# A change to a kernel

A Trainium2 kernel in raw Bass. Each change is traced through the code before it is run; then its result is given, and at the end why.

## The inputs

From the reference program:

~~~python
kernel_name = 'mk_seq_postln_d1_jaxref_r8_6f9bcb'
~~~

The reference program's inputs, by name, type and shape:

~~~text
L0_attn_x: float32 [4, 512, 256]
L0_attn_A_log: float32 [256, 16]
L0_attn_D: float32 [256]
L0_attn_W_x: float32 [96, 256]
L0_attn_W_dt: float32 [256, 64]
L0_attn_b_dt: float32 [256]
L0_ffn_router_w: float32 [256, 8]
L0_ffn_w1: float32 [8, 256, 1024]
L0_ffn_w2: float32 [8, 512, 256]
L0_ffn_w_gate: float32 [256, 1024]
L0_ffn_w_up: float32 [256, 1024]
L0_ffn_w_down: float32 [1024, 256]
~~~

## The kernel

This version passes the check below. Parts that the changes do not touch are left out, as marked.

~~~python
from contextlib import ExitStack
import numpy as np
import concourse.bass as bass
from concourse import mybir
P = 128
NB = 4
L = 512
T = NB * L
D = 256
DT = D // P
NS = 16
GC = P // NS
NG = D // GC
NQ = NG // 4
R = 64
XR = R + 2 * NS
TT = L // P
E = 8
INTER = 512
SI = 1024
NI = SI // P
NBLK = (2 * T) // P + E - 1
REGION = T + P
NLIST = E * REGION + P
ROW = D + 2
TRASH = T
EPS = 1e-5
# ... lines 28 to 31 left out
ACT = mybir.ActivationFunctionType
ALU = mybir.AluOpType
AX = mybir.AxisListType.X
ds = bass.ds
PREP = ["dp", "z0", "z1", "B", "C"]
FIRST_QUAD = ["x0", "x1", "x2", "x3"]
RING = 3
TURN = ["turn0", "turn1"]
GATES = [f"{w}{i}" for i in range(NI) for w in "gu"]
BANK = {"down0": 0, "dp": 1, "z0": 2, "z1": 1, "down1": 0, "turn0": 2, "turn1": 1, "back0": 1, "back1": 2,
        "logits": 0, "C": 1, "x0": 0, "x1": 2, "x2": 0, "x3": 2, "g0": 2, "u0": 0, "tokens": 1, "g1": 2, "u1": 0, "g2": 1, "u2": 2, "ranks": 0,
        "g3": 1, "u3": 2, "g4": 0, "u4": 1, "g5": 2, "u5": 0, "g6": 1, "u6": 2, "g7": 0, "u7": 1}
NWORK = 7
NRAW = 4
LATE = ["down0.2", "down0.3", "down0", "down1"] + [f"down1.{k}" for k in range(4)]
TENSOR_AT = {0: ["down0.2", "dp"], 1: ["down0.3", "z0"], 2: ["z1"], 3: ["turn0", "turn1"], 4: ["down1.0"],
# ... lines 48 to 51 left out
SCALAR_AT = {2: ["dp"], 3: ["z0"], 4: ["z1"], 5: ["log"], 7: ["turn0", "turn1"], 9: ["back0", "back1"], 11: ["twin"],
             12: ["logits"], 14: ["g0", "C"], 16: ["g1"], 18: ["g2"], 19: ["ex"], 20: ["g3"], 22: ["g4"], 24: ["g5"],
             26: ["g6"], 28: ["g7"]}
VECTOR_AT = {3: ["down0"], 4: ["turn0", "turn1"], 7: ["delta"], 8: ["dx"], 9: ["down1"], 10: ["back0", "back1"],
             14: ["tokens", "first"], 15: ["u0", "second"], 17: ["u1"], 18: ["ranks"], 19: ["u2", "ex"], 20: ["rows"],
             21: ["u3"], 23: ["u4"], 25: ["u5"], 27: ["u6"], 29: ["u7"]}
POOL_AT = {5: ["rstd"], 16: ["g0"], 17: ["tok"], 20: ["g2"], 21: ["scatter0"], 22: ["scatter1"], 23: ["scatter2"],
# ... lines 59 to 63 left out
SHARED_ACT = {22: 0, 24: 1, 26: 2, 28: 3}
SHARED_DVE = {23: 0, 25: 1, 27: 2, 29: 3}
LAST_QUAD_AT = 2
Y1_AT, Y0_AT = 2, 22
RT_STEPS = 21
PREP_STEPS = PREP + ["log", "delta", "dx"]
def side_steps(tables, b, n):
    for name in tables[min(b, 1)].get(n, ()):
        m = b + (1 if name in PREP_STEPS else -2 if name in LATE else -1)
        if 0 <= m < NB:
            yield m, name
LAST, REST = NB - 1, NB - 2
AFTER = ([(REST, "down0.2"), (LAST, "quad"), (REST, "down0.3"), (LAST, "turn0"), (LAST, "turn1")]
# ... lines 77 to 81 left out
DVE_GATED = (0, 1, 2, 3, 5, 7)
def count_uses():
    held, uses = [0] * NWORK, {}
    def use(m, name, k):
        held[k] += 1
        uses[m, name] = (k, held[k])
# ... lines 88 to 90 left out
    for b in range(NB):
        for n in range(NG):
            for m, name in side_steps((TENSOR_0, TENSOR_AT), b, n):
                name, _, piece = name.partition(".")
                if piece in ("", "0") and name in BANK:
                    use(m, name, BANK[name])
    k = 1
    for m, name in AFTER:
        name, _, piece = name.partition(".")
        if name != "quad" and piece in ("", "0"):
            use(m, name, k)
            k = (k + 1) % NWORK
    return uses, held
USES, HELD = count_uses()
SCAN_ACT, SETUP_ACT, SCAN_DVE, SETUP_DVE = 3, 7, 5, 9
PACK = [("wp", DT * XR), ("bcsel", 2 * P), ("bdt", DT), ("dpar", DT), ("alog", NG), ("ysel", 4 * 32),
        ("ident", P), ("rw", DT * E), ("rev", E), ("region", E), ("expert", E), ("block", NBLK)]
COL = {}
for _name, _n in PACK:
    COL[_name] = (sum(n for _, n in COL.values()) if COL else 0, _n)
NPACK = sum(n for _, n in PACK)
def program(nc, A, out):
    acc_d = nc.dram_tensor("acc_rows", [T + P, D], F32).ap()
    dd_d = nc.dram_tensor("delta_rows", [NB, 2, DT, 4, GC, 4, L], F32).ap()
    slot_d = nc.dram_tensor("slots", [NLIST, ROW], F32).ap()
    with ExitStack() as ctx:
        top = [(nc.sbuf_base + 63) // 64 * 64]
        def at(name, shape, dt=F32, offset=None):
            size = int(np.prod(shape[1:])) * (2 if dt == BF16 else 4)
            if offset is None:
                offset = top[0]
                top[0] += (size + 31) // 32 * 32
            return nc.alloc_sbuf_tensor_at(name, shape, dt, offset=offset)
        def sem(name):
            return ctx.enter_context(nc.semaphore(name))
        pk = at("pack", [P, NPACK])
        def col(name, rows=P):
            o, n = COL[name]
            return pk[0:rows, o:o + n]
        ident = col("ident")
        rev, region = col("rev"), col("region")
# ... lines 132 to 158 left out
        cnti = at("cnti", [1, 2, E], I32)
        pads = at("pads", [1, E], I32)
        btw_offset = top[0]
        btw = at("btw", [1, NBLK, E], F32, btw_offset)
        btc = at("btc", [1, 8, NBLK], F32, btw_offset + 1248)
        info = at("info", [1, 2, NBLK], I32, btw_offset + 2496)
        lgt = at("lgt", [2 * E, L], F32, btw_offset)
        top[0] = btw_offset + 2816
        rT_offset = top[0]
        rT = at("rT", [P, DT, L])
        xhi = at("xhi", [P, DT, L], F32R)
        xlo = at("xlo", [P, DT, L], F32R)
        xe_offset = top[0]
        xe = at("xe", [P, 2, TT, ROW])
        wd = at("wd", [P, NI, D])
        th_offset = top[0]
        th = at("th", [P, 2, L])
        gh = at("gh", [P, 2, L])
        act_offset = top[0]
        act = at("act", [P, NI, L])
        wg_hi = at("wg_hi", [P, 2, DT, SI], F32R)
        wg_lo = at("wg_lo", [P, 2, DT, SI], F32R)
        lower_raw = at("lower_raw", [P, 2, P], F32, th_offset)
        wg_raw = at("wg_raw", [P, 2, DT, SI], F32, act_offset)
        epoch = top[0]
        KB = 1024
        wide = [[at(f"wide_delta{k}", [P, 4, L], F32, epoch + 8 * k * KB) for k in range(RING)],
                [at(f"wide_dx{k}", [P, 4, L], F32, epoch + o * KB) for k, o in enumerate((32, 48, 64))]]
        h = at("h", [P, 4, L], F32, epoch + 24 * KB)
        rel = at("rel", [P, DT, L], F32, epoch + 56 * KB)
        lnt = at("lnt", [P, DT, L], F32, epoch + 60 * KB)
        rel_0 = at("rel_0", [P, DT, L], F32, epoch + 8 * KB)
        sel = at("sel", [P, 4, P], F32, epoch + 12 * KB)
        bb = at("bb", [P, L], F32, epoch + 14 * KB)
        hc = at("hc", [P, 8, L], F32, epoch + 72 * KB)
        xT = at("xT", [P, DT, T], F32, epoch + 88 * KB)
        cc = at("cc", [P, 2, L], F32, epoch + 104 * KB)
        top[0] = epoch + 112 * KB
        dps = at("dps", [XR, L])
        aneg = at("aneg", [P, NG])
        dp1 = at("dp1", [P, DT])
        end_scan = top[0]
        assert end_scan <= nc.sbuf_usable_end, (end_scan, nc.sbuf_usable_end)
        w1_bytes = 2 * DT * 2 * INTER * 4
        w1_offset = epoch - E // 2 * w1_bytes
        assert w1_offset == th_offset - NI * D * 4
        w1 = at("w1", [P, E, 2, DT, 2 * INTER], F32R, w1_offset)
        w2 = at("w2", [P, E, INTER // P, D], F32, epoch + 64 * KB)
        w1_raw = at("w1_raw", [P, NRAW, 2 * INTER], F32, epoch + 96 * KB)
        sg = at("sg", [P, 2, INTER], F32, epoch + 96 * KB)
        ab = at("ab", [P, 2, INTER], F32, epoch + 100 * KB)
        xb = at("xb", [P, 4, D], F32, rT_offset)
        xbT = at("xbT", [P, 2, 2, DT, P], F32R, rT_offset + 4 * KB)
        aT = at("aT", [P, 2, INTER], F32, rT_offset + 8 * KB)
        ob = at("ob", [P, 2, D], F32, xe_offset)
        top[0] = w1_offset
        fin = at("fin", [P, NB, TT, D])
        fin_o = at("fin_o", [P, NB, TT, D])
        fin_bn = at("fin_bn", [P, NB * TT, 6])
        fin_mv = at("fin_mv", [P, NB * TT, 2])
        fin_ve = at("fin_ve", [P, NB * TT])
        fin_rs = at("fin_rs", [P, NB * TT])
        fin_nb = at("fin_nb", [P, NB * TT])
        fin_half = at("fin_half", [P, NB * TT])
        assert top[0] <= w1_offset + E * w1_bytes
        bank = [ctx.enter_context(nc.psum_tensor(f"bank{k}", [P, L], F32)) for k in range(8)]
        da, b_p, yp, work = bank[0:3], bank[3], bank[4], bank[5:8]
        shared_banks = [*work, *da, b_p]
        gate_p, up_p = [bank[0], bank[2]], [bank[1], bank[3]]
        xt_p, at_p, out_p = bank[4], bank[5], bank[6:8]
        packed = sem("packed")
        x_in = sem("x_in")
        shared_in = sem("shared_in")
        down_in = sem("down_in")
        tok_in = sem("tok_in")
        lower_in = sem("lower_in")
        sel_in = sem("sel_in")
        twin_ready = sem("twin_ready")
        tok_ready = sem("tok_ready")
        const_ready = sem("const_ready")
        dconst = sem("dconst")
        full = [sem(f"work_full{k}") for k in range(NWORK)]
        drained = [sem(f"work_drained{k}") for k in range(NWORK)]
        z_exp = sem("z_exp")
        z_log = sem("z_log")
        delta_ready = sem("delta_ready")
        dx_ready = sem("dx_ready")
        kept = [sem("delta_kept"), sem("dx_kept")]
        wide_in = [[sem(f"wide_{w}_in{k}") for k in range(RING)] for w in ("delta", "dx")]
        first = {n: sem(f"first_{n}") for n in ("exp", "log", "delta", "dx")}
        first_kept = sem("first_dx_kept")
        expanded = sem("expanded")
        b_ready = sem("b_ready")
        bb_ready = sem("bb_ready")
        decay_ready = sem("decay_ready")
        bx_ready = sem("bx_ready")
        scanned = sem("scanned")
        hc_ready = sem("hc_ready")
        y_quads = sem("y_quads")
        y_taken = sem("y_taken")
        stats = sem("stats")
        bn_step = sem("bn_step")
        rs_step = sem("rs_step")
        rstd_ready = sem("rstd_ready")
        xhi_ready = sem("xhi_ready")
        picked = sem("picked")
        ex_ready = sem("ex_ready")
        rt_step = sem("rt_step")
        ent_ready = sem("ent_ready")
        scattered = sem("scattered")
        gated_ready = [sem("gated_even_ready"), sem("gated_odd_ready")]
        sums_out = sem("sums_out")
        info_ready = sem("info_ready")
        pads_ready = sem("pads_ready")
        raw_in = [sem(f"raw_in{k}") for k in range(NRAW)]
        early_in = [sem(f"early_in{e}") for e in range(E // 2)]
        hi_split = sem("hi_split")
        lo_split = sem("lo_split")
        w2_in = sem("w2_in")
        list_in = [sem(f"list_in{k}") for k in range(8)]
        rows_in = [sem(f"rows_in{k}") for k in range(4)]
        xt_full = sem("xt_full")
        xb_hi_ready = sem("xb_hi_ready")
        xbT_ready = sem("xbT_ready")
        gate_full = sem("gate_full")
        up_full = sem("up_full")
# ... lines 285 to 300 left out
        def xn_of(k):
            return xe[:, k, :, 0:D]
        def rel_of(m):
            return rel if m else rel_0
        def filled(eng, m, name):
            k, u = USES[m, name]
            eng.wait_ge(full[k], u)
            return shared_banks[k]
        def drain_of(eng, m, name):
            k, u = USES[m, name]
            eng.wait_ge(drained[k], u)
        def drained_by(instr, m, name):
            instr.then_inc(drained[USES[m, name][0]], 1)
        def wide_is_in(eng, what, k):
            eng.wait_ge(wide_in[what][k % RING], 16 * ((k - (NQ, 1)[what]) // RING + 1))
        def kept_with(m):
            return 64 * DT * m, 64 * (1 + DT * m)
        def alone(eng):
            eng.sem_inc(passed, 1)
        def blocks(eng, step):
            rounds = (NBLK - 5) // 4 - 1
            for c in range(4):
                step(0, c)
            for i in range(rounds):
                for c in range(4, 8):
                    step(i, c)
            for c in range(4 * rounds + 4, NBLK):
                step(0, c)
        @block.tensor
        def _(pe):
            def fill(m, name):
                k, u = USES[m, name]
                if u > 1:
                    pe.wait_ge(drained[k], u - 1)
                elif k == 6:
                    pe.wait_ge(bx_ready, NG * NB)
                elif k >= 3:
                    pe.wait_ge(scanned, NG * NB)
                return shared_banks[k]
            def filled_by(mm, m, name):
                mm.then_inc(full[USES[m, name][0]], 1)
            def prep(m, name):
                if name == "dp":
                    pe.wait_ge(x_in, 16 * (m + 1))
                    w = fill(m, name)
                    for k in range(DT):
                        mm = nc.tensor.matmul(w[0:XR, :], col("wp")[:, k * XR:(k + 1) * XR],
                                              xT[:, k, m * L:(m + 1) * L], start=(k == 0), stop=(k == DT - 1))
                elif name in ("z0", "z1"):
                    w = fill(m, name)
                    dt = int(name[1])
                    if dt == 0:
                        drain_of(pe, m, "dp")
                    mm = nc.tensor.matmul(w[:, :], col("bcsel")[0:R, dt * P:(dt + 1) * P], dps[0:R, :], start=True, stop=True)
                elif name == "B":
                    drain_of(pe, m, "dp")
                    if m > 0:
                        pe.wait_ge(bx_ready, NG * m)
                    nc.tensor.matmul(b_p[:, :], col("bcsel")[R:XR, 0:P], dps[R:XR, :], start=True,
                                     stop=True).then_inc(b_ready, 1)
                    return
                else:
                    w = fill(m, name)
                    mm = nc.tensor.matmul(w[:, :], col("bcsel")[R:XR, P:2 * P], dps[R:XR, :], start=True, stop=True)
                filled_by(mm, m, name)
            def sum_quad(b, k):
                pe.wait_ge(hc_ready, NG * b + 4 * k + 4)
                if k % 4 == 0 and b + k > 0:
                    pe.wait_ge(y_taken, DT * b + k // 4)
                for q in range(4):
                    mm = nc.tensor.matmul(yp[32 * q:32 * q + 32, :], col("ysel")[:, (k % 4) * 32:(k % 4) * 32 + 32],
                                          hc[:, (4 * k + q) % 8, :], start=(k % 4 == 0), stop=(k % 4 == 3))
                mm.then_inc(y_quads, 1)
            def post(m, name):
                if name in ("turn0", "turn1"):
# ... lines 376 to 379 left out
                    for t in range(2):
                        for dt in range(DT):
                            mm = nc.tensor.transpose(w[:, t * D + dt * P:t * D + (dt + 1) * P],
                                                     rT[:, dt, (2 * i + t) * P:(2 * i + t + 1) * P], ident)
                    filled_by(mm, m, name)
                elif name in ("back0", "back1"):
                    dt = int(name[4])
                    if dt == 0:
                        drain_of(pe, m, "turn1")
                    w = fill(m, name)
                    for t in range(TT):
                        mm = nc.tensor.transpose(w[:, t * P:(t + 1) * P], xe[:, 0, t, dt * P:(dt + 1) * P], ident)
                    filled_by(mm, m, name)
                elif name == "logits":
                    drain_of(pe, m, "back1")
                    w = fill(m, name)
                    terms = [(x, k) for x in (xhi, xlo) for k in range(DT)]
                    for i, (x, k) in enumerate(terms):
                        mm = nc.tensor.matmul(w[0:2 * E, :], rw[:, k, :, :].rearrange("p s e -> p (s e)"), x[:, k, :],
                                              start=(i == 0), stop=(i == len(terms) - 1))
                    filled_by(mm, m, name)
                elif name == "tokens":
                    drain_of(pe, m, "logits")
                    w = fill(m, name)
                    for t in range(TT):
                        mm = nc.tensor.transpose(w[:, t * 2 * E:(t + 1) * 2 * E], lgt[:, t * P:(t + 1) * P],
                                                 ident[0:2 * E, 0:2 * E])
                    filled_by(mm, m, name)
                elif name == "ranks":
                    pe.wait_ge(picked, m + 1)
                    w = fill(m, name)
                    flat = oh_b[:, :, :].rearrange("p t e -> p (t e)")
                    nc.tensor.matmul(w[:, 0:TT * E], lower[:, 0, :], flat, start=True, stop=True)
                    mm = nc.tensor.matmul(w[:, TT * E:2 * TT * E], lower[:, 1, :], flat, start=True, stop=True)
                    filled_by(mm, m, name)
                elif name[0] in "gu":
                    i, side = int(name[1:]), "gu".index(name[0])
                    w = fill(m, name)
                    terms = [(a, x, k) for a, x in ((wg_hi, xhi), (wg_hi, xlo), (wg_lo, xhi)) for k in range(DT)]
                    for t, (a, x, k) in enumerate(terms):
                        mm = nc.tensor.matmul(w[:, :], a[:, side, k, i * P:(i + 1) * P], x[:, k, :],
                                              start=(t == 0), stop=(t == len(terms) - 1))
                    filled_by(mm, m, name)
                else:
                    name, piece = name.split(".")
                    i, piece = int(name[4]), int(piece)
                    w = shared_banks[USES[m, name][0]] if piece else fill(m, name)
                    t = piece // 2
                    for k in range(piece % 2 * NI // 2, (piece % 2 + 1) * NI // 2):
                        if i == 0 and t == 0:
                            pe.wait_ge(gated_ready[k % 2], NI // 2 * m + k // 2 + 1)
                        mm = nc.tensor.matmul(w[:, t * D:(t + 1) * D],
                                              act[:, k, (2 * i + t) * P:(2 * i + t + 1) * P], wd[:, k, :],
                                              start=(k == 0), stop=(k == NI - 1))
                    if piece == 3:
                        filled_by(mm, m, name)
            def spread(dst, n, rows):
                dt, k, q = n // 16, n // 4 % 4, n % 4
                r = slice(32 * q, 32 * q + 32)
                return nc.tensor.matmul(dst[:, :], sel[r, k, :], rows[r, dt, :], start=True, stop=True)
            def expand(n):
                if n % 16 == 0:
                    pe.wait_ge((first["delta"], delta_ready)[n // 16], 1)
                if n >= 3:
                    pe.wait_ge(scanned, n - 2)
                spread(da[n % 3], n, rel_0).then_inc(expanded, 1)
            pe.wait_ge(packed, 16)
            for name in PREP:
                prep(0, name)
            pe.wait_ge(const_ready, SCAN_ACT)
            pe.wait_ge(sel_in, 16)
            expand(0)
            pe.wait_ge(first["dx"], 1)
            for q in range(4):
                w = fill(0, f"x{q}")
                filled_by(spread(w, q, lnt), 0, f"x{q}")
                if q < 2:
                    expand(q + 1)
            for b in range(NB):
                if b == 1:
                    pe.wait_ge(const_ready, SETUP_ACT)
                    pe.wait_ge(dconst, SETUP_DVE)
                    pe.wait_ge(down_in, 16)
                for n in range(NG):
                    if b == 0 and n > 2:
                        expand(n)
                    if n % 4 == 3 and n > 3:
                        sum_quad(b, n // 4 - 1)
                    if n == LAST_QUAD_AT and b > 0:
                        sum_quad(b - 1, NQ - 1)
                    for m, name in side_steps((TENSOR_0, TENSOR_AT), b, n):
                        (prep if name in PREP else post)(m, name)
            w1_flat = w1[:, :, :, :, :].rearrange("p e s k n -> p (e s k n)")
            w2_flat = w2[:, :, :, :].rearrange("p e k n -> p (e k n)")
            def turn_rows(i):
                pe.wait_ge(rows_in[i % 4], 16 * (i // 4 + 1))
                if i >= 1:
                    pe.wait_ge(xbT_ready, i)
                for dt in range(DT):
                    mm = nc.tensor.transpose(xt_p[:, dt * P:(dt + 1) * P], xb[:, i % 4, dt * P:(dt + 1) * P], ident)
                mm.then_inc(xt_full, 1)
            def up(i):
                expert = pe.value_load(info[0:1, 0, i:i + 1], min_val=0, max_val=E - 1)
                base = pe.snap((E - 1) * (2 * DT * 2 * INTER) - expert * (2 * DT * 2 * INTER))
                pe.wait_ge(lo_split, pe.snap(expert * DT + DT))
                alone(pe)
                pe.wait_ge(xbT_ready, i + 1)
                if i >= 2:
                    pe.wait_ge(ab_ready, i - 1)
                else:
                    for k in (3 + 2 * i, 4 + 2 * i):
                        pe.wait_ge(drained[k], HELD[k])
                for half, (dst, done) in enumerate(((gate_p, gate_full), (up_p, up_full))):
                    terms = [(k, x, w) for k in range(DT) for x, w in ((0, 0), (0, 1), (1, 0))]
                    for t, (k, x, w) in enumerate(terms):
                        mm = nc.tensor.matmul(dst[i % 2][:, :], xbT[:, i % 2, x, k, :],
                                              w1_flat[:, ds(base + ((w * DT + k) * 2 + half) * INTER, INTER)],
                                              start=(t == 0), stop=(t == len(terms) - 1))
                    mm.then_inc(done, 1)
            def turn_act(i):
                pe.wait_ge(ab_ready, i + 1)
                if i >= 1:
                    pe.wait_ge(aT_ready, i)
                for k in range(INTER // P):
                    mm = nc.tensor.transpose(at_p[:, k * P:(k + 1) * P], ab[:, i % 2, k * P:(k + 1) * P], ident)
                mm.then_inc(at_full, 1)
            def down(i):
                expert = pe.value_load(info[0:1, 0, i:i + 1], min_val=0, max_val=E - 1)
                base = pe.snap(expert * (INTER // P * D))
                pe.wait_ge(aT_ready, i + 1)
                if i >= 2:
                    pe.wait_ge(ob_ready, i - 1)
                for k in range(INTER // P):
                    mm = nc.tensor.matmul(out_p[i % 2][:, 0:D], aT[:, i % 2, k * P:(k + 1) * P],
                                          w2_flat[:, ds(base + k * D, D)], start=(k == 0), stop=(k == INTER // P - 1))
                mm.then_inc(out_full, 1)
            for m, name in AFTER:
                if name == "quad":
                    sum_quad(m, NQ - 1)
                elif (m, name) == (LAST, "down1.3"):
                    turn_rows(0)
                    post(m, name)
# ... lines 522 to 536 left out
        def _(se):
            act_ = nc.scalar.activation
            def prep(m, name):
                if name == "dp":
                    w = filled(se, m, name)
                    drained_by(act_(dps[:, :], w[0:XR, :], ACT.Copy), m, name)
                elif name in ("z0", "z1"):
                    dt = int(name[1])
                    if m > 0:
                        for k in range(2):
                            if kept_with(m - 1)[k]:
                                se.wait_ge(kept[k], kept_with(m - 1)[k])
                    w = filled(se, m, name)
                    rel = rel_of(m)
                    bias = col("bdt")[:, dt:dt + 1]
                    act_(lnt[:, dt, :], w[:, :], ACT.Abs, bias=bias)
                    drained_by(act_(rel[:, dt, :], w[:, :], ACT.Relu, bias=bias), m, name)
                elif name == "log":
                    drain_of(se, m, "z1")
                    act_(lnt[:, :, :], lnt[:, :, :], ACT.Exp, scale=-1.0).then_inc(z_exp, 1)
                    se.wait_ge(z_exp, m + 1)
                    act_(lnt[:, :, :], lnt[:, :, :], ACT.Ln, bias=1.0).then_inc(z_log, 1)
                else:
                    w = filled(se, m, name)
                    if m >= 2:
                        se.wait_ge(hc_ready, NG * (m - 1))
                    drained_by(act_(cc[:, m % 2, :], w[:, :], ACT.Copy), m, name)
            def post(m, name):
                if name in ("turn0", "turn1"):
# ... lines 566 to 570 left out
                    for t in range(2):
                        a = act_(xe[:, 0, 2 * i + t, 0:D], w[:, t * D:(t + 1) * D], ACT.Identity,
                                 bias=nbias[:, 2 * i + t:2 * i + t + 1], scale=rstd[:, 2 * i + t:2 * i + t + 1])
                    drained_by(a, m, name)
                elif name == "twin":
                    drain_of(se, m, "turn1")
                    if m > 0:
                        if m == LAST:
                            se.wait_ge(sums_out, 16 * NB)
                        else:
                            drain_of(se, m - 1, "down1")
                    act_(xn_of(1), xn_of(0), ACT.Copy).then_inc(twin_ready, 1)
                elif name in ("back0", "back1"):
                    dt = int(name[4])
                    w = filled(se, m, name)
                    act_(xhi[:, dt, :], w[:, :], ACT.Copy).then_inc(xhi_ready, 1)
                elif name == "logits":
                    w = filled(se, m, name)
                    drained_by(act_(lgt[:, :], w[0:2 * E, :], ACT.Copy), m, name)
                elif name == "ex":
                    se.wait_ge(picked, m + 1)
                    act_(ex[:, :], gap[:, :], ACT.Exp).then_inc(ex_ready, 1)
                else:
                    i = int(name[1:])
# ... lines 595 to 597 left out
                    if i >= 2:
                        se.wait_ge(gated_ready[i % 2], NI // 2 * m + i // 2)
                    act_(gh[:, i % 2, :], w[:, :], ACT.Copy, scale=0.5)
                    drained_by(act_(th[:, i % 2, :], w[:, :], ACT.Tanh, scale=0.5), m, name)
            se.wait_ge(packed, 16)
            act_(aneg[:, :], col("alog"), ACT.Exp).then_inc(const_ready, 1)
            act_(rw[:, :, 0, :], col("rw").rearrange("p (k e) -> p k e", e=E), ACT.Copy).then_inc(const_ready, 1)
            se.wait_ge(lower_in, 16)
            act_(lower[:, :, :], lower_raw[:, :, :], ACT.Copy).then_inc(const_ready, 1)
            for name in ("dp", "z0", "z1"):
                prep(0, name)
            drain_of(se, 0, "z1")
            for dt in range(DT):
                act_(lnt[:, dt, :], lnt[:, dt, :], ACT.Exp, scale=-1.0).then_inc((first["exp"], z_exp)[dt], 1)
            for dt in range(DT):
                se.wait_ge((first["exp"], z_exp)[dt], 1)
                act_(lnt[:, dt, :], lnt[:, dt, :], ACT.Ln, bias=1.0).then_inc((first["log"], z_log)[dt], 1)
            se.wait_ge(b_ready, 1)
            act_(bb[:, :], b_p[:, :], ACT.Copy).then_inc(bb_ready, 1)
            act_(ex[:, :], col("alog")[:, 0:TT], ACT.Exp)
            se.wait_ge(dconst, SCAN_DVE)
            for b in range(NB):
                for n in range(NG):
                    k, q = (NG * b + n) // 4, n % 4
                    decay = da[(NG * b + n) % 3][:, :]
                    if b == 0:
                        se.wait_ge(expanded, n + 1)
                        delta = decay
                    else:
                        wide_is_in(se, 0, k)
                        se.wait_ge(scanned, NG * b + n - 2)
                        delta = wide[0][k % RING][:, q, :]
                    act_(decay, delta, ACT.Exp, scale=aneg[:, n:n + 1]).then_inc(decay_ready, 1)
                    if b + n == 0:
                        prep(0, "C")
                    for m, name in side_steps((SCALAR_0, SCALAR_AT), b, n):
                        (prep if name in PREP_STEPS else post)(m, name)
                    if b == 0 and n in SHARED_ACT:
                        side, k = divmod(SHARED_ACT[n], DT)
                        se.wait_ge(shared_in, 16)
                        act_(wg_hi[:, side, k, :], wg_raw[:, side, k, :], ACT.Copy).then_inc(const_ready, 1)
            def split(j):
                e, k = divmod(j, DT)
                if e < E // 2:
                    se.wait_ge(early_in[e], 16)
                    if e < 2:
                        se.wait_ge(scanned, NG * NB)
                    else:
                        se.wait_ge(decay_ready, NG * NB)
                    raw = w1[:, E - 1 - e, 1, k, :].bitcast(F32)
                else:
                    se.wait_ge(raw_in[(j - E) % NRAW], 16 * ((j - E) // NRAW + 1))
                    filled(se, LAST, "u7" if e < 6 else "down1")
                    raw = w1_raw[:, (j - E) % NRAW, :]
                act_(w1[:, E - 1 - e, 0, k, :], raw, ACT.Copy).then_inc(hi_split, 1)
            for j in range(4):
                split(j)
            for name in ("turn0", "turn1", "back0", "back1", "logits"):
                post(LAST, name)
            split(4)
            for name in ("g0", "twin", "g1", "ex"):
                post(LAST, name)
            for j in range(5, E):
                split(j)
            for i in range(2, NI):
                post(LAST, f"g{i}")
            for j in range(E, 12):
                split(j)
            def rows(i):
                se.wait_ge(xt_full, i + 1)
                if i >= 2:
                    se.wait_ge(up_full, i - 1)
                act_(xbT[:, i % 2, 0, :, :].rearrange("p k t -> p (k t)"), xt_p[:, 0:D],
                     ACT.Copy).then_inc(xb_hi_ready, 1)
            def silu(i):
                se.wait_ge(gate_full, i + 1)
                if i >= 2:
                    se.wait_ge(ab_ready, i - 1)
                else:
                    se.wait_ge(lo_split, E + NRAW + 1)
                act_(sg[:, i % 2, :], gate_p[i % 2][:, :], ACT.Silu).then_inc(sg_ready, 1)
            def scale(i):
                se.wait_ge(out_full, i + 1)
                se.wait_ge(list_in[i % 8], 16 * (i // 8 + 1))
                if i >= 2:
                    se.wait_ge(added, 16 * (i - 1))
                if i == 0:
                    se.wait_ge(sums_out, 16 * (NB + 1))
                act_(ob[:, i % 2, :], out_p[i % 2][:, 0:D], ACT.Copy,
                     scale=lst[:, i % 8, 1:2]).then_inc(ob_ready, 1)
            rows(0)
            rows(1)
            for j in range(12, DT * E):
                split(j)
            silu(0)
            for i in range(NBLK):
                if i + 2 < NBLK:
                    rows(i + 2)
                if i + 1 < NBLK:
                    silu(i + 1)
# ... lines 698 to 700 left out
            for b in range(NB - 1):
                se.wait_ge(fin_rstd, b + 1)
                for t in range(TT):
                    j = b * TT + t
                    a = act_(fin_o[:, b, t, :], fin[:, b, t, :], ACT.Identity,
                             bias=fin_nb[:, j:j + 1], scale=fin_rs[:, j:j + 1])
                a.then_inc(fin_ready, 1)
        @block.vector
        def _(ve_):
            tt = nc.vector.tensor_tensor
            chain = {"k": 0}
            def prep(m, name):
                if name == "delta":
                    ve_.wait_ge(z_log, m + 1)
                    tt(out=rel[:, :, :], in0=rel[:, :, :], in1=lnt[:, :, :], op=ALU.add).then_inc(delta_ready, 1)
                else:
                    ve_.wait_ge(delta_ready, m + 1)
                    ve_.wait_ge(x_in, 16 * (m + 1))
                    tt(out=lnt[:, :, :], in0=rel[:, :, :], in1=xT[:, :, m * L:(m + 1) * L],
                       op=ALU.mult).then_inc(dx_ready, 1)
            def drive(k):
                b = k // NQ
                ve_.wait_ge(b_ready, b + 1)
                wide_is_in(ve_, 1, k)
                at_ = wide[1][k % RING]
                wide_b = b_p[:, :].unsqueeze(1).to_broadcast([P, 4, L])
                tt(out=at_[:, :, :], in0=at_[:, :, :], in1=wide_b, op=ALU.mult).then_inc(bx_ready, 8 if k == 1 else 4)
            def drive_first(q):
                ve_.wait_ge(bb_ready, 1)
                w = filled(ve_, 0, f"x{q}")
                drained_by(tt(out=wide[1][0][:, q, :], in0=w[:, :], in1=bb[:, :], op=ALU.mult), 0, f"x{q}")
            def scan(b, n):
                ve_.wait_ge(decay_ready, NG * b + n + 1)
                if NG * b + n < 4:
                    drain_of(ve_, 0, f"x{n}")
                else:
                    ve_.wait_ge(bx_ready, NG * b + n + 1)
                if NG * b + n >= 4:
                    ve_.wait_ge(hc_ready, NG * b + n - 3)
                nc.vector.tensor_tensor_scan(out=h[:, n % 4, :], data0=da[(NG * b + n) % 3][:, :],
                                             data1=wide[1][(NG * b + n) // 4 % RING][:, n % 4, :],
                                             initial=0.0, op0=ALU.mult, op1=ALU.add).then_inc(scanned, 1)
            def take_y(b, dt):
                ve_.wait_ge(y_quads, NQ * b + 4 * dt + 4)
                nc.vector.scalar_tensor_tensor(out=rT[:, dt, :], in0=xT[:, dt, b * L:(b + 1) * L],
                                               scalar=dp1[:, dt:dt + 1], in1=yp[:, :], op0=ALU.mult,
                                               op1=ALU.add).then_inc(y_taken, 1)
            def post(m, name):
                def link(instr):
                    chain["k"] += 1
                    instr.then_inc(rt_step, 1)
                    ve_.wait_ge(rt_step, RT_STEPS * m + chain["k"])
                def per_token(ap):
                    return ap.unsqueeze(2).to_broadcast([P, TT, E])
                def per_expert(ap):
                    return ap.unsqueeze(1).to_broadcast([P, TT, E])
# ... lines 757 to 835 left out
            def gate(m, i):
                drain_of(ve_, m, f"u{i}")
                tt(out=act[:, i, :], in0=act[:, i, :], in1=gh[:, i % 2, :],
                   op=ALU.mult).then_inc(gated_ready[i % 2], 1)
# ... lines 840 to 845 left out
            tt(out=rw[:, :, 1, :], in0=col("rw").rearrange("p (k e) -> p k e", e=E),
               in1=rw[:, :, 0, :].bitcast(F32), op=ALU.subtract).then_inc(dconst, 1)
            ve_.wait_ge(x_in, 16)
            for dt in range(DT):
                ve_.wait_ge((first["log"], z_log)[dt], 1)
                tt(out=rel_0[:, dt, :], in0=rel_0[:, dt, :], in1=lnt[:, dt, :],
                   op=ALU.add).then_inc((first["delta"], delta_ready)[dt], 1)
                ve_.wait_ge((first["delta"], delta_ready)[dt], 1)
                tt(out=lnt[:, dt, :], in0=rel_0[:, dt, :], in1=xT[:, dt, 0:L],
                   op=ALU.mult).then_inc((first["dx"], dx_ready)[dt], 1)
            ve_.wait_ge(dconst, SCAN_DVE)
            for b in range(NB):
                if b == 1:
                    ve_.wait_ge(dconst, SETUP_DVE)
                for n in range(NG):
# ... lines 861 to 871 left out
                    if b == 0 and n in SHARED_DVE:
                        side, k = divmod(SHARED_DVE[n], DT)
                        ve_.wait_ge(const_ready, SCAN_ACT + SHARED_DVE[n] + 1)
                        tt(out=wg_lo[:, side, k, :], in0=wg_raw[:, side, k, :],
                           in1=wg_hi[:, side, k, :].bitcast(F32), op=ALU.subtract).then_inc(dconst, 1)
            def split(j):
                e, k = divmod(j, DT)
                ve_.wait_ge(hi_split, j + 1)
                at_ = w1[:, E - 1 - e, :, k, :]
                raw = at_[:, 1, :].bitcast(F32) if e < E // 2 else w1_raw[:, (j - E) % NRAW, :]
                tt(out=at_[:, 1, :], in0=raw, in1=at_[:, 0, :].bitcast(F32), op=ALU.subtract).then_inc(lo_split, 1)
            split(0)
            split(1)
# ... lines 885 to 900 left out
            def info_link(instr):
                blk["k"] += 1
                instr.then_inc(info_step, 1)
                ve_.wait_ge(info_step, blk["k"])
            def by_expert(ap):
                return ap.unsqueeze(1).to_broadcast([1, NBLK, E])
            def by_block(ap):
                return ap.unsqueeze(2).to_broadcast([1, NBLK, E])
# ... lines 909 to 942 left out
            def rows_lo(i):
                ve_.wait_ge(xb_hi_ready, i + 1)
                at_ = xbT[:, i % 2, :, :, :].rearrange("p s k t -> p s (k t)")
                tt(out=at_[:, 1, :], in0=xt_p[:, 0:D], in1=at_[:, 0, :].bitcast(F32),
                   op=ALU.subtract).then_inc(xbT_ready, 1)
            def gated(i):
                ve_.wait_ge(sg_ready, i + 1)
                ve_.wait_ge(up_full, i + 1)
                if i >= 2:
                    ve_.wait_ge(at_full, i - 1)
                else:
                    ve_.wait_ge(lo_split, E + NRAW + 2)
                tt(out=ab[:, i % 2, :], in0=up_p[i % 2][:, :], in1=sg[:, i % 2, :], op=ALU.mult).then_inc(ab_ready, 1)
            def turned(i):
                ve_.wait_ge(at_full, i + 1)
                if i >= 2:
                    ve_.wait_ge(out_full, i - 1)
                nc.vector.tensor_copy(aT[:, i % 2, :], at_p[:, :]).then_inc(aT_ready, 1)
# ... lines 961 to 989 left out
        def _(po):
# ... lines 991 to 1000 left out
                                 op0=ALU.mult).then_inc(rs_step, 1)
                po.wait_ge(rs_step, 2 * k + 2 + own)
                alone(po)
                po.tensor_tensor(out=nbias[:, r], in0=nbias[:, r], in1=rstd[:, r], op=ALU.mult).then_inc(done, 1)
            def post(m, name):
                if name == "rstd":
                    po.wait_ge(stats, 2 * (m + 1))
                    if m > 0:
                        drain_of(po, m - 1, "turn1")
                    rstd_of(0, TT, rstd_ready, m, (mv, ve, mhalf, rstd, nbias))
                elif name == "tok":
                    if m > 0:
                        po.wait_ge(scattered, 128 * m)
                    po.tensor_copy(xe[:, :, :, D:D + 1].squeeze(3).bitcast(I32),
                                   tok[:, m, :].unsqueeze(1).to_broadcast([P, 2, TT])).then_inc(tok_ready, 1)
                elif name[0] == "g":
                    i = int(name[1:])
                    drain_of(po, m, f"u{i}")
                    alone(po)
                    po.tensor_tensor(out=act[:, i, :], in0=act[:, i, :], in1=gh[:, i % 2, :],
                                     op=ALU.mult).then_inc(gated_ready[i % 2], 1)
                else:
                    k, t = divmod(int(name[7:]), TT)
                    if k + t == 0:
                        po.wait_ge(tok_ready, m + 1)
                    if k == 1:
                        po.wait_ge(twin_ready, m + 1)
                    po.wait_ge(ent_ready, m + 1)
                    alone(po)
                    po.indirect_dma_start(out=slot_d, in_=xe[:, k, t, :], in_offset=None,
                                          out_offset=bass.IndirectOffsetOnAxis(ap=pos[:, m, k, t:t + 1], axis=0)
                                          ).then_inc(scattered, 16)
            po.wait_ge(dconst, 2)
            for b in range(NB):
                if b == 1:
                    po.wait_ge(tok_in, 16)
                for n in range(NG):
                    po.wait_ge(scanned, NG * b + n + 1)
                    if n == 0:
                        drain_of(po, b, "C")
                    if NG * b + n >= 8:
                        po.wait_ge(y_quads, NQ * b + (n - 8) // 4 + 1)
                    alone(po)
                    po.tensor_tensor(out=hc[:, n % 8, :], in0=h[:, n % 4, :], in1=cc[:, b % 2, :],
                                     op=ALU.mult).then_inc(hc_ready, 1)
                    for m, name in side_steps((POOL_0, POOL_AT), b, n):
                        post(m, name)
            post(LAST, "rstd")
            post(LAST, "tok")
            for j in range(2 * TT):
                post(LAST, f"scatter{j}")
            for i in range(NI):
                if i not in DVE_GATED:
                    post(LAST, f"g{i}")
            def add(i):
                po.wait_ge(ob_ready, i + 1)
                if i >= 1:
                    po.wait_ge(added, 16 * i)
                alone(po)
                po.indirect_dma_start(out=acc_d, in_=ob[:, i % 2, :], in_offset=None, compute_op=ALU.add,
                                      out_offset=bass.IndirectOffsetOnAxis(ap=lst[:, i % 8, 0:1].bitcast(I32), axis=0)
                                      ).then_inc(added, 16)
            po.wait_ge(sums_out, 16 * (NB + 1))
            for i in range(NBLK - 1):
                add(i)
            add(NBLK - 1)
            po.memset(fin_half[:, :], -0.5).then_inc(rs_step, 1)
# ... lines 1068 to 1071 left out
        def _(sp):
            sp.dma_start(pk[:, :], A["pack"]).then_inc(packed, 16)
            sp.dma_start(xT[:, :, 0:L], A["xT"][:, :, 0:L]).then_inc(x_in, 16)
            sp.dma_start(sel[:, :, :], A["sel"]).then_inc(sel_in, 16)
            sp.dma_start(lower_raw[:, :, :], A["lower"]).then_inc(lower_in, 16)
            sp.dma_start(tok[:, :, :], A["tok"]).then_inc(tok_in, 16)
            def rows_to(m, what, dt, done):
                for q in range(4):
                    sp.dma_start(dd_d[m, what, dt].rearrange("k c q l -> q (k c) l")[q],
                                 (rel, lnt)[what][32 * q:32 * q + 32, dt, :]).then_inc(done, 16)
            def keep(m, what):
                sp.wait_ge((delta_ready, dx_ready)[what], m + 1)
                for dt in range(DT):
                    rows_to(m, what, dt, kept[what])
            def load_wide(k, what):
                b, c = divmod(k, NQ)
                if b == 0 and c < 4:
                    sp.wait_ge(first_kept, 64)
                else:
                    sp.wait_ge(kept[what], kept_with(b)[what])
                if what == 1 and k >= RING:
                    sp.wait_ge(scanned, 4 * (k - RING + 1))
                if what == 0 and k >= NQ + RING - 1:
                    sp.wait_ge(decay_ready, 4 * (k - RING + 1))
                sp.dma_start(wide[what][k % RING][:, :, :].rearrange("p q l -> p (q l)"),
                             dd_d[b, what, c // 4, c % 4].rearrange("c q l -> c (q l)").unsqueeze(0)
                             .to_broadcast([NS, GC, 4 * L])).then_inc(wide_in[what][k % RING], 16)
            def rows_of(table, m):
                return table[m * L:(m + 1) * L, :].rearrange("(t p) d -> p t d", p=P)
            def store(m):
                src = gh[:, :, :].rearrange("p i (t d) -> p (i t) d", d=D) if m < REST else xn_of(1)
                drain_of(sp, m, "down1")
                alone(sp)
                sp.dma_start(rows_of(acc_d, m), src).then_inc(sums_out, 16)
            sp.wait_ge(first["dx"], 1)
            rows_to(0, 1, 0, first_kept)
            load_wide(1, 1)
# ... lines 1109 to 1111 left out
            def load_x(b):
                sp.wait_ge(x_in, 16 * b)
                sp.dma_start(xT[:, :, b * L:(b + 1) * L], A["xT"][:, :, b * L:(b + 1) * L]).then_inc(x_in, 16)
            load_x(1)
            def load_early(e):
                sp.dma_start(w1[:, E - 1 - e, 1, :, :].bitcast(F32), A["w1"][:, e, :, :]).then_inc(early_in[e], 16)
            def load_piece(j):
                if j >= E + NRAW:
                    sp.wait_ge(lo_split, j - NRAW + 1)
                sp.dma_start(w1_raw[:, (j - E) % NRAW, :],
                             A["w1"][:, j // DT, j % DT, :]).then_inc(raw_in[(j - E) % NRAW], 16)
            def load_w2(lo_, hi_):
                sp.dma_start(w2[:, lo_:hi_, :, :], A["w2"][:, lo_:hi_, :, :]).then_inc(w2_in, 16)
            for k in range(RING, NQ * NB):
# ... lines 1126 to 1131 left out
                if k == 5:
                    sp.dma_start(wd[:, :, :], A["wd"]).then_inc(down_in, 16)
                    sp.dma_start(acc_d[T:T + P, :], A["empty"][:, 0:D]).then_inc(sums_out, 16)
                    sp.dma_start(slot_d[E * REGION:NLIST, :], A["empty"]).then_inc(padded, 16)
                if b == 0 and c >= 6:
                    keep(1, c - 6)
                if k == 7:
# ... lines 1139 to 1162 left out
            def pad(e):
                row = sp.value_load(pads[0:1, e:e + 1], min_val=0, max_val=E * REGION - P)
                sp.dma_start(slot_d[ds(row, P), :], A["empty"]).then_inc(padded, 16)
# ... lines 1166 to 1168 left out
            def list_row(i):
                return sp.value_load(info[0:1, 1, i:i + 1], min_val=0, max_val=NLIST - P)
            def fetch(i):
                row = list_row(i)
                if i >= 4:
                    sp.wait_ge(xt_full, i - 3)
                if i >= 8:
                    sp.wait_ge(added, 16 * (i - 7))
                alone(sp)
                sp.dma_start(xb[:, i % 4, :], slot_d[ds(row, P), 0:D]).then_inc(rows_in[i % 4], 16)
                sp.dma_start(lst[:, i % 8, :], slot_d[ds(row, P), D:ROW]).then_inc(list_in[i % 8], 16)
# ... lines 1180 to 1201 left out
def kernel(**inputs):
# ... lines 1203 to 1206 left out
    def tiles(a):
        return np.ascontiguousarray(a.reshape(-1, P, a.shape[-1]).transpose(1, 0, 2))
    a_log = np.asarray(inputs["L0_attn_A_log"]).reshape(DT, 4, 4, GC, NS).transpose(4, 3, 0, 2, 1).reshape(P, NG)
    parts = {
        "wp": tiles(w_x.T).reshape(P, -1),
        "bdt": np.asarray(inputs["L0_attn_b_dt"]).reshape(DT, P).T,
        "dpar": np.asarray(inputs["L0_attn_D"]).reshape(DT, P).T,
        "alog": a_log,
        "rw": tiles(np.asarray(inputs["L0_ffn_router_w"])).reshape(P, -1),
# ... lines 1216 to 1229 left out
    for name, v in (("rev", E - np.arange(E)), ("region", REGION * np.arange(E)), ("expert", np.arange(E)),
                    ("block", np.arange(NBLK))):
        parts[name] = np.tile(v.astype(np.float32), (P, 1))
    sel = np.zeros((P, 4, P), np.float32)
# ... lines 1234 to 1253 left out
    args = {n: nc.dram_tensor(f"in_{n}", a.shape, mybir.dt.from_np(a.dtype), kind="ExternalInput").ap()
            for n, a in arrays.items()}
    out = nc.dram_tensor("out", (T, D), F32, kind="ExternalOutput").ap()
# ... lines 1257 to 1260 left out
~~~

## The check

Each version is built for the chip and then run in the instruction-level simulator with its race detector on. The run must end, and the outputs must be finite and agree with the reference within bounds. A version can fail by a data race, a semaphore race, a deadlock, NaN or inf, wrong values, a read of memory that it has not written, or a refusal by the build. The simulator fills memory that was never written with NaN and refuses most reads of bytes that still belong to an earlier tile. The race detector takes semaphore waits and drains, with what follows from them, as order. Queue order serves between TensorE's matmuls and transposes, except in the row-tile case below; on another engine it does not order a compute instruction's write after an earlier compute instruction's read, whatever the distance. It also counts as data races, when nothing orders them, two engines on one PSUM bank and 32-partition quadrant, reads included; two matmuls from different row tiles of one tiling mode into one bank and quadrant; and two Pool instructions in which different Q7 cores both read or both write the same 16 partitions, the cores being counted from each operand's start partition. A wait on an engine's compute instruction covers its earlier compute instructions. Most reads of SBUF or PSUM bytes last written under another tensor's name are refused, padding included.

## Change 1, to the kernel above

~~~diff
--- before.py
+++ after.py
@@ -189,6 +189,7 @@
         lnt = at("lnt", [P, DT, L], F32, epoch + 60 * KB)
         rel_0 = at("rel_0", [P, DT, L], F32, epoch + 8 * KB)
         sel = at("sel", [P, 4, P], F32, epoch + 12 * KB)
+        sel_r = at("sel_r", [P, 4, P], F32R, epoch + 24 * KB - 8 * KB)
         bb = at("bb", [P, L], F32, epoch + 14 * KB)
         hc = at("hc", [P, 8, L], F32, epoch + 72 * KB)
         xT = at("xT", [P, DT, T], F32, epoch + 88 * KB)
@@ -248,6 +249,8 @@
         first = {n: sem(f"first_{n}") for n in ("exp", "log", "delta", "dx")}
         first_kept = sem("first_dx_kept")
         expanded = sem("expanded")
+        first_hi = sem("first_hi")
+        first_lo = sem("first_lo")
         b_ready = sem("b_ready")
         bb_ready = sem("bb_ready")
         decay_ready = sem("decay_ready")
@@ -433,16 +436,22 @@
                                               start=(k == 0), stop=(k == NI - 1))
                     if piece == 3:
                         filled_by(mm, m, name)
-            def spread(dst, n, rows):
+            def spread(dst, n, parts):
                 dt, k, q = n // 16, n // 4 % 4, n % 4
                 r = slice(32 * q, 32 * q + 32)
-                return nc.tensor.matmul(dst[:, :], sel[r, k, :], rows[r, dt, :], start=True, stop=True)
+                for t, (which, rows) in enumerate(parts):
+                    mm = nc.tensor.matmul(dst[:, :], which[r, k, :], rows[r, dt, :], start=(t == 0),
+                                          stop=(t == len(parts) - 1))
+                return mm
             def expand(n):
-                if n % 16 == 0:
-                    pe.wait_ge((first["delta"], delta_ready)[n // 16], 1)
+                if n == 0:
+                    pe.wait_ge(first["delta"], 1)
+                elif n == 4 or n == 16:
+                    pe.wait_ge(first_lo, n // 16 + 1)
                 if n >= 3:
                     pe.wait_ge(scanned, n - 2)
-                spread(da[n % 3], n, rel_0).then_inc(expanded, 1)
+                parts = [(sel, rel_0)] if n < 4 else [(sel_r, xhi), (sel_r, xlo)]
+                spread(da[n % 3], n, parts).then_inc(expanded, 1)
             pe.wait_ge(packed, 16)
             for name in PREP:
                 prep(0, name)
@@ -452,7 +461,7 @@
             pe.wait_ge(first["dx"], 1)
             for q in range(4):
                 w = fill(0, f"x{q}")
-                filled_by(spread(w, q, lnt), 0, f"x{q}")
+                filled_by(spread(w, q, [(sel, lnt)]), 0, f"x{q}")
                 if q < 2:
                     expand(q + 1)
             for b in range(NB):
@@ -630,6 +639,10 @@
                     act_(decay, delta, ACT.Exp, scale=aneg[:, n:n + 1]).then_inc(decay_ready, 1)
                     if b + n == 0:
                         prep(0, "C")
+                        act_(sel_r[:, :, :], sel[:, :, :], ACT.Copy).then_inc(first_hi, 1)
+                    if b == 0 and n < DT:
+                        se.wait_ge((first["delta"], delta_ready)[n], 1)
+                        act_(xhi[:, n, :], rel_0[:, n, :], ACT.Copy).then_inc(first_hi, 1)
                     for m, name in side_steps((SCALAR_0, SCALAR_AT), b, n):
                         (prep if name in PREP_STEPS else post)(m, name)
                     if b == 0 and n in SHARED_ACT:
@@ -1031,6 +1044,10 @@
                                           out_offset=bass.IndirectOffsetOnAxis(ap=pos[:, m, k, t:t + 1], axis=0)
                                           ).then_inc(scattered, 16)
             po.wait_ge(dconst, 2)
+            for dt in range(DT):
+                po.wait_ge(first_hi, dt + 2)
+                po.tensor_tensor(out=xlo[:, dt, :], in0=rel_0[:, dt, :], in1=xhi[:, dt, :].bitcast(F32),
+                                 op=ALU.subtract).then_inc(first_lo, 1)
             for b in range(NB):
                 if b == 1:
                     po.wait_ge(tok_in, 16)
~~~

### Trace

1. The diff, hunk by hunk.
- A new SBUF tensor `sel_r`, `[P, 4, P]` F32R, sits at `epoch + 24 * KB - 8 * KB`.
- New semaphores are `first_hi` and `first_lo`.
- `spread` takes a list of (selector, rows) pairs and accumulates them in one group.
- `expand(n)` uses `(sel, rel_0)` for n < 4, then `(sel_r, xhi), (sel_r, xlo)`. It waits `first["delta"]` at 0 and `first_lo` at 4 (value 1) and 16 (value 2).
- The x0..x3 spreads pass `[(sel, lnt)]`.
- ScalarE at b = 0, n = 0 copies `sel` to `sel_r`; at n = 0 and 1 it copies `rel_0` to `xhi`.
- Pool, before its loop, writes `xlo[:, dt, :]` for dt = 0, 1.

2. Does the first part of the block see written operands? ScalarE increments `first_hi` to 1 (`sel_r`), 2 (`xhi[:, 0]`) and 3 (`xhi[:, 1]`). Pool waits `dt + 2`, so 2 and then 3. Both waits cover the needed `xhi` half and the earlier `sel_r` copy. PE waits `first_lo` >= 1 before `expand(4)` and >= 2 before `expand(16)`. n = 4..15 use dt = 0 and n = 16..31 use dt = 1, so each read follows its writer. This closes.

3. Does ScalarE read `sel` before it lands? The copy stands after `se.wait_ge(expanded, n + 1)` with n = 0. `expand(0)` stands behind `pe.wait_ge(sel_in, 16)`, so `sel` is in. The `rel_0` reads wait `first["delta"]` and `delta_ready` at 1, which are the VectorE adds for dt = 0 and 1. Pool reads `rel_0` after `first_hi`, hence after those adds. The later VectorE multiply only reads `rel_0`.

4. Can the new waits form a cycle? Pool waits `first_hi` >= 3 before its first `hc`. ScalarE reaches that at n = 1, needing `expanded` >= 2. None of these needs Pool. PE then waits `first_lo` at `expand(4)`, and its first `sum_quad` comes only later in the loop. The early h ring lets four scans run before `hc_ready` matters. No cycle.

5. Are the operands legal and the values right? Both matmul operands are F32R for n >= 4 and both F32 for n < 4. All the terms of one n use the same 32 partitions, so no two row tiles share a group. The first term has `start`, the last has `stop`. The Pool instruction touches SBUF only. `xhi` plus `xlo` is the same two-part split used for the logits, and the printed inputs do not contradict a selector of small exact values. Banks `da` keep their old waits: `scanned` >= n - 2.

6. Who else uses `xhi` and `xlo` early? The printed writers are `back0`/`back1` at b = 1, n = 9 on ScalarE. By then ScalarE has passed `expanded` >= 32, which covers every `expand` read of `xhi`. `xhi` and `xlo` lie below `xe_offset`, and the w1 overlay starts at `wd`, above `xe`. `back` fills on PE precede the hidden VectorE write of `xlo`, so that write is ordered too. This closes.

7. Now the bytes of `sel_r`. It takes 4 * 128 * 4 = 2048 bytes per partition: epoch + 16 KB to epoch + 18 KB. The ring buffers `wide_delta{k}` are 8 KB each at 8k KB: number 0 takes 0 to 8, number 1 takes 8 to 16, number 2 takes 16 to 24 KB. `rel_0`, `sel` and `bb` (8 to 16 KB) all lie in number 1. `sel_r` lies in number 2 instead.

8. When is each first filled? Delta loads serve b >= 1, since `wide_is_in` subtracts `NQ` = 8 for delta. Load k = 8 goes to 8 % 3 = 2, k = 9 to 0, k = 10 to 1. The guard is `if what == 0 and k >= NQ + RING - 1`, so k >= 10. Load 10 waits `decay_ready` >= 4 * 8 = 32, after all 32 expands, which protects `rel_0`, `sel` and `bb`. Load 8 has no such guard. Its only printed wait inside `load_wide` is `kept[0]` >= `kept_with(1)[0]` = 128.

9. What does `kept[0]` >= 128 imply? The eight delta stores for m = 1 have ended. They come from `keep(1, 0)` at k = 6, after `delta_ready` >= 2. That is the VectorE `delta` for m = 1, a side step inside b = 0 (n = 7 in the printed steady table; the table for b = 0 is left out). It reads `rel` and `lnt`, and says nothing about `expand(24..31)`.

10. Could an earlier SP wait supply the order? `load_wide(8, 1)`, if issued first, waits `scanned` >= 4 * (8 - 3 + 1) = 24. `scanned` >= 24 implies `decay_ready` >= 24 and `expanded` >= 24, so expands 0..23 are done. `expand(26)` waits `scanned` >= 24 itself, and `expand(31)` waits `scanned` >= 29. So expands 26..31, still reading `sel_r[r, k, :]`, are unordered with the DMA of load 8. Even the dx wait of k = 9, `scanned` >= 28, would leave `expand(30)` and `expand(31)` open. The exact issue order lies partly in left-out lines of the SP loop, but a wait for all of batch 0 there would make the k >= 10 guard needless for load 10.

11. Does the DMA cover those bytes? `load_wide` writes `wide[0][2][:, :, :]` on all 128 partitions, 8 KB each, including 16 to 18 KB. For n = 28..31, k = 3 in the selector, `sel_r[:, 3, :]` is at 17.5 to 18 KB, inside it. `expand(31)` can thus read delta rows in place of the selector. PE queue order cannot hold back an SP DMA; the Trainium skill's DMA page gives completion semaphores as the ordering tool, and no semaphore here carries the end of the expands to load 8.

12. Weighing. The handshake, operands and deadlock questions close in steps 2 to 6. The fault is the write of `wide_delta2` by load 8 against the last `sel_r` reads. If the DMA lands first, the later read would also meet bytes of another tensor (G) or wrong values, but the unordered pair is the underlying fault on either schedule. The forecast is a data race.

Verdict before the run: it fails with a data race (chance of passing: 6 in 100).

### Result

The version failed with a data race.

~~~text
RaceCondition: Single-core race (core 0)
WRITE(wide_delta2_97) without proper synchronization with prior op READ(sel_r_106) which is PE instruction #68, but this WRITE is only synchronized with PE instructions through #62. The current op is SDMA packets on HWDGE queue of SP (qSPDynamicHW) engines 0,1,2,3,4,5,6,7,8,9,10,11,12,13,14,15 (#43 on engine 0).
Prior Instruction I-243 :  PE Matmult out=[dt.float32@bank2_set:[[512, 128], [1, 512]]] in=[dt.float32r@xlo_85_set+512:[[1024, 32], [1, 512]], dt.float32r@sel_r_106_set+128:[[512, 32], [1, 128]]] start_tensor_calc=False stop_tensor_calc=True tile_size=(32, 128) tile_position=(0, 0)  update:S[expanded]++1
Current Instruction I-10087 :  SP DMACopy wait:S[delta_kept]>=128 out=[dt.float32@wide_delta2_97_set:[[2048, 128], [1, 1], [1, 2048]]] in=[dt.float32@delta_rows_set+262144:[[0, 16], [2048, 8], [1, 2048]]] queue=qSPDynamicHW mode=Copy oob_is_err=True cce_op=AluOpType.bypass single_packet=False ant_dge_precooked=False  update:S[wide_delta_in2]+=16
~~~

## Trying a fix

Steps 7, 8 and 11 found it. The reader, `sel_r` offset 128, `xlo` offset 512, partition 0, is `expand(20)`; SP's `wide_delta2` write has only `delta_kept` >= 128. `sel_r` needs bytes outside that buffer; a longer SP wait could block loads on which the scans depend.

~~~diff
--- before.py
+++ after.py
@@ -190,5 +190,5 @@
         rel_0 = at("rel_0", [P, DT, L], F32, epoch + 8 * KB)
         sel = at("sel", [P, 4, P], F32, epoch + 12 * KB)
-        sel_r = at("sel_r", [P, 4, P], F32R, epoch + 24 * KB - 8 * KB)
+        sel_r = at("sel_r", [P, 4, P], F32R, epoch + 108 * KB)
         bb = at("bb", [P, L], F32, epoch + 14 * KB)
         hc = at("hc", [P, 8, L], F32, epoch + 72 * KB)
~~~

The selector's 2 KB move to 108 to 110 KB, past the end of `cc` and below `dps` at 112 KB, so no delta load touches them. The new neighbour is `w1_raw` slot 3, first loaded by piece 11. Its loads are likely late, since slots 0 to 2 overlay `xT` and `cc`, which the last batch uses; that SP order rests on left-out lines. Values and handshakes stay unchanged. Chance of passing: 88 in 100.

The patched version passed the check.

The run confirms that the moved selector meets no race in the simulator; the patched version was not run on a chip. The patch cures the fault and gives up no part of the change. "has only `delta_kept` >= 128" holds of the wait on the instruction; the message also orders the write after the PE instructions through #62. The last batch uses `xT` and `cc`, but slot 0 overlays only `xT` columns of batches 0 and 1, so the argument for late loads does not reach that slot. The late `w1_raw` load was a guess at left-out lines.

## Why change 1 failed

The rule, no write over bytes whose read is unordered, comes from the message. Before the change, `rel_0`, `sel` and `bb` shared bytes with `wide_delta1`, whose first load waits for 32 decays; nothing of batch 0 lay in `wide_delta2`. A chip could be harmed: by the message nothing keeps the SP DMA off the selector's last reads, and the Trainium skill's page "DMA: Bandwidth & Descriptors" gives completion semaphores as the DMA ordering tool (not run).

The trace in hindsight. The forecast was right. Steps 7 and 8 decided it. Step 10 understates the open reads twice. `scanned` >= 24 proves only expands 0..23, so 24..31 would be open, not just 26..31. `scanned` >= 28 leaves 28..31 open, not just 30 and 31. Its premise, "if issued first", was a guess on left-out SP lines, and the message refutes it: `scanned` >= 24 before load 8 would have covered `expand(20)`, which is open. The closing inference there, that a full wait would make the k >= 10 guard needless, was likewise a guess; the result settles that no such wait stands before load 8. Step 9 took its n from the steady table, as it said, though b = 0 uses the left-out one.

To carry over. When a scratch tensor is laid over a ring of DMA buffers, find the first load into that exact slot and check that its own waits, or waits its issuing engine passed before it, cover all the scratch tensor's readers; a guard written for a neighbouring slot does not carry over.
